# A change to a kernel

A Trainium2 kernel in raw Bass. Each change is traced through the code before it is run; then its result is given, and at the end why.

## The inputs

From the reference program:

~~~python
kernel_name = 'mk_xattn_seq_d2_seqx_r4_7a4cc7'
~~~

The reference program's inputs, by name, type and shape:

~~~text
x: float32 [2, 1024, 256]
ctx_768: float32 [2, 77, 192]
L0_xattn_wq1: float32 [256, 1024]
L0_xattn_wk1: float32 [256, 1024]
L0_xattn_wv1: float32 [256, 1024]
L0_xattn_wo1: float32 [1024, 256]
L0_xattn_bo1: float32 [256]
L0_xattn_wq2: float32 [256, 1024]
L0_xattn_wk2: float32 [192, 1024]
L0_xattn_wv2: float32 [192, 1024]
L0_xattn_wo2: float32 [1024, 256]
L0_xattn_bo2: float32 [256]
L0_xattn_w_ff1: float32 [256, 2048]
L0_xattn_b_ff1: float32 [2048]
L0_xattn_w_ff2: float32 [1024, 256]
L0_xattn_b_ff2: float32 [256]
L0_xattn_g1: float32 [256]
L0_xattn_b1: float32 [256]
L0_xattn_g2: float32 [256]
L0_xattn_b2: float32 [256]
L0_xattn_g3: float32 [256]
L0_xattn_b3: float32 [256]
L1_xattn_ln1_g: float32 [256]
L1_xattn_ln1_b: float32 [256]
L1_xattn_ln2_g: float32 [256]
L1_xattn_ln2_b: float32 [256]
L1_xattn_ln3_g: float32 [256]
L1_xattn_ln3_b: float32 [256]
L1_xattn_sa_wq: float32 [256, 1024]
L1_xattn_sa_wk: float32 [256, 1024]
L1_xattn_sa_wv: float32 [256, 1024]
L1_xattn_sa_wo: float32 [1024, 256]
L1_xattn_sa_bo: float32 [256]
L1_xattn_ca_wq: float32 [256, 1024]
L1_xattn_ca_wk: float32 [192, 1024]
L1_xattn_ca_wv: float32 [192, 1024]
L1_xattn_ca_wo: float32 [1024, 256]
L1_xattn_ca_bo: float32 [256]
L1_xattn_ff_w1: float32 [256, 2048]
L1_xattn_ff_b1: float32 [2048]
L1_xattn_ff_w2: float32 [1024, 256]
L1_xattn_ff_b2: float32 [256]
~~~

## The kernel

This version passes the check below. Parts that the changes do not touch are left out, as marked.

~~~python
import collections
from contextlib import ExitStack
import numpy as np
import concourse.bass as bass
from concourse import mybir
from concourse.alu_op_type import AluOpType as ALU
F32 = mybir.dt.float32
F16 = mybir.dt.float16
ACT = mybir.ActivationFunctionType
AX = mybir.AxisListType
P = 128
BATCH, TOKENS, DIM = 2, 1024, 256
LAYERS = 2
ROUNDS = LAYERS * BATCH
HEADS, DH = 16, 64
# ... lines 16 to 20 left out
TILES = TOKENS // P
KC = DIM // P
BLK = 512
BLKS = TOKENS // BLK
W_SCALE = 64.0
# ... lines 26 to 28 left out
VW = 2 * DH + 1
# ... lines 30 to 32 left out
PIECE = 1024
FF_CHUNKS = FF // P
PIECES = 10
GROUPS = TILES // 2
X_HEADS = HEADS // 2
X_HALF = X_HEADS * CTX
X_TILES = 5
# ... lines 40 to 44 left out
X_PARTS = [(i, h) for i in range(X_TILES) for h in range(X_HEADS)
# ... lines 46 to 49 left out
CTX_COLS = 186
def x_offset(i):
    return i * X_STRIDE % CTX
def x_parts(j):
    half, i = divmod(j, X_TILES)
    out = []
    for n, (tile, h) in enumerate(X_PARTS):
        if tile == i:
            tiles = [t for t, other in X_PARTS if other == h]
# ... lines 59 to 80 left out
HIGH = ("q", "k", "v", "merge", "ck", "cm", "cv")
# ... lines 82 to 87 left out
SCORE_RING, PEAK_RING, HIGH_RING = 2, 2, 1
# ... lines 89 to 95 left out
def maxima(par, head):
    first = [Step("arrive", 0, par, 0, 0)] if head == 0 else []
    tiles = [[Step("max", (t, h), par, head, 0) for h in range(BLKS)] for t in range(TILES)]
    tiles[0] = first + tiles[0]
    tiles[-1] = tiles[-1] + [Step("combine", 0, par, head, 0)]
    return tiles
def low(s, par, head):
# ... lines 103 to 109 left out
    par, last, first = pair % 2, pair == PAIRS - 1, pair == 0
    nxt, behind = (((par, 1), (1 - par, 0)), ((1 - par, 0), (1 - par, 1)))[head]
    prv = (par, 0) if head == 1 else (1 - par, 1)
    before = head == 1 or not first
    after = (1 - head) if last else 2
# ... lines 115 to 188 left out
ALL = collections.Counter(s.kind for s in STEPS)
HIGHS = sum(ALL[k] for k in HIGH)
class Pace:
# ... lines 192 to 195 left out
    def walk(self, do, until=None):
        while self.next < len(STEPS):
            s = STEPS[self.next]
            self.next += 1
            if s.kind == "mark":
                if s.step == until:
                    return
                continue
            if s.kind == "unit":
                self.unit = s.par, s.head
                self.at, self.units = self.units // 2, self.units + 1
            do(s, self.at + s.ahead)
            self.passed[s.kind] += 1
    def here(self, *kinds):
        return sum(self.passed[k] for k in kinds)
    def n(self, *kinds, times=1):
        return (self.round * sum(ALL[k] for k in kinds) + self.here(*kinds)) * times
# ... lines 213 to 216 left out
    def tiles(self, step):
# ... lines 218 to 224 left out
def build(nc, io):
    ctx = ExitStack()
    with ctx:
# ... lines 228 to 239 left out
        first_high = [work[1], work[3], four[0], four[1], work[1], work[3]]
# ... lines 241 to 243 left out
        def high_bank(n):
            return first_high[n] if n < len(first_high) else self_high
# ... lines 246 to 261 left out
        t32 = sb("t32", [P, 2, KC, 2 * P])
        hT = [sb(f"hT{i}", [P, KC, TOKENS], F16) for i in range(2)]
        cT = [[sb(f"cT{b}{i}", [P, 2, CTX_COLS], F16) for i in range(2)] for b in range(BATCH)]
# ... lines 265 to 277 left out
        kb = [[sb(f"kb{p}{i}", [P, TOKENS], F16) for i in range(2)] for p in range(2)]
# ... lines 279 to 285 left out
        o_nat = sb("o_nat", [P, 2, TILES, P])
        oT = [sb(f"oT{i}", [P, PAIRS, TOKENS], F16) for i in range(2)]
        x_next = prob32[:, 2:4, :].rearrange("p s (t d) -> p (s t) d", d=DIM)
        gelu32 = prob32[:, :, 0:BLK]
        inner32 = prob32[:, :, BLK:2 * BLK]
        kd = [sb(f"kd{i}", [P, 2 * CTX], F16) for i in range(2)]
        xv = sb("xv", [P, 2 * len(X_PARTS), VW], F16)
        mask = sb("mask", [P, len(X_PARTS)])
        spread_rows = sb("spread_rows", [P, X_HALF], F16)
        x_shift = sb("x_shift", [P, TILES, HEADS], F16)
# ... lines 296 to 302 stand in the diff
        ones_ready = sem("ones_ready")
        x_loaded = sem("x_loaded")
        next_loaded = sem("next_loaded")
        rows_loaded = sem("rows_loaded")
        ctx_loaded = sem("ctx_loaded")
        params_loaded = sem("params_loaded")
        ctx_high = sem("ctx_high")
        ctx_split = sem("ctx_split")
        raw_loaded = [sem(f"raw_loaded_{e}") for e in ("even", "odd")]
# ... lines 312 to 317 left out
        y_free = sem("y_free")
# ... lines 319 to 327 left out
        names = ("peak_full peak_free work_full work_high work_free scores_full exp_done refined polished probs_used "
# ... lines 329 to 349 left out
        x_stored = sem("x_stored")
        CREDIT = 1
        held = sem("held")
        block = ctx.enter_context(nc.Block())
        def hold(eng, sem_, value):
            eng.wait_ge(sem_, value)
            eng.sem_inc(held, 1)
        @block.sync
        def _(sp):
            fetched = [0]
            def fetch(g, kind, n):
                i, l = fetched[0], g // BATCH
                fetched[0] += 1
                e = i % 2
                if kind == "W":
                    dest, source = raw[e][:, :], io["pieces"][l * PIECES + n, :, :]
                else:
                    dest, source = raw[e][:, 0:6 * P], io["pairs"][(2 * l + (kind == "C")) * PAIRS + n, :, :]
                if i >= 2:
                    sp.wait_ge(raw_used[e], i // 2)
                sp.dma_start(dest, source).then_inc(raw_loaded[e], 16)
            def store(g):
                sp.wait_ge(y_free, (g + 1) * (3 * TILES) + 2)
                sp.dma_start(io["out"][g % BATCH, :, :].rearrange("(t p) d -> p t d", p=P),
                             x[:, :, :]).then_inc(x_stored, 16)
            def load_next(g):
                source = io["x"] if g < BATCH else io["out"]
                sp.dma_start(x_next, source[g % BATCH, :, :].rearrange("(t p) d -> p t d", p=P))\
                  .then_inc(next_loaded, 16)
            def load_rows(l):
                sp.dma_start(rows[:, :, :], io["rows"][bass.ds(l, 1), :, :]
                             .to_broadcast([P, 3, DIM])).then_inc(rows_loaded, 16)
            def attention(g):
                pace = Pace(g)
                source = io["x"] if g < BATCH else io["out"]
                def spread(which, step):
                    hold(sp, a.work_free, pace.n("take") + 1 + HIGH_RING)
                    if step.ahead:
                        sp.wait_ge(a.scores_full, pace.pairs(2 * TILES) + (CREDIT - 4 * TILES))
                    for head in range(2):
                        mine, others = [slice(r, r + DH) for r in (head * DH, (1 - head) * DH)]
                        up, low = [part[mine, :] for part in staged["qk".index(which)]]
                        qa_, qb_, ka_, kb_ = [t[step.par][head] for t in (qa, qb, ka, kb)]
                        if which == "q":
                            moves = [(qa_[mine, :], up), (qa_[others, :], up), (qb_[mine, :], low)]
                        else:
                            moves = [(ka_[mine, :], up), (ka_[others, :], low), (kb_[mine, :], up)]
                        for dest, source in moves:
                            sp.dma_start(dest, source).then_inc((a.head0_ready, a.head1_ready)[head], 16)
                def do(step, pair):
                    if step.kind == "fetch":
                        kind, n = step.step
                        if n < PAIRS:
                            fetch(g, kind, n)
                        elif g + 1 < ROUNDS:
                            fetch(g + 1, kind, n - PAIRS)
                    elif step.kind == "reload" and g:
                        sp.wait_ge(x_stored, g * 16 + CREDIT)
                        sp.dma_start(x[:, :, :], source[g % BATCH, :, :].rearrange("(t p) d -> p t d", p=P))\
                          .then_inc(x_loaded, 16)
                    elif step.kind == "take" and step.step == ("q", BLKS - 1):
                        spread("q", step)
                    elif step.kind == "take" and step.step == ("k", BLKS - 1):
                        spread("k", step)
                    elif step.kind == "shift":
                        sp.wait_ge(a.peak_free, pace.n(*PEAK) + 1 + PEAK_RING)
                        row = DH if step.head == 0 else 0
                        sp.dma_start(qb[step.par][step.head][row:row + 1, :]
                                     .rearrange("o (t c) -> o t c", t=TILES),
                                     shift_rows[:, :]).then_inc(a.row_ready, 16)
                pace.walk(do, "max0")
                if g:
                    store(g - 1)
                pace.walk(do)
            sp.sem_inc(x_stored, CREDIT)
            sp.sem_inc(a.head0_ready, CREDIT)
            sp.sem_inc(a.head1_ready, CREDIT)
            sp.sem_inc(a.row_ready, CREDIT)
            load_next(0)
            fetch(0, "S", 0)
            sp.dma_start(params[:, :, :], io["params"].rearrange("l p n -> p l n")).then_inc(params_loaded, 16)
            fetch(0, "C", 0)
            sp.dma_start(c32, io["ctx"][:, :]).then_inc(ctx_loaded, 16)
            sp.dma_start(x[:, :, :], io["x"][0, :, :].rearrange("(t p) d -> p t d", p=P)).then_inc(x_loaded, 16)
            load_rows(0)
            fetch(0, "S", 1)
            fetch(0, "W", 0)
            for g in range(ROUNDS):
                attention(g)
                for n in (8, 9):
                    fetch(g, "W", n)
                if g + 1 < ROUNDS:
                    hold(sp, y_full, g * (3 * TILES) + TILES + 1)
                    load_next(g + 1)
                for n in (6, 7):
                    fetch(g, "W", n)
                if g + 1 < ROUNDS:
                    fetch(g + 1, "S", 1)
                    fetch(g + 1, "W", 0)
# ... lines 449 to 456 stand in the diff
            pool.memset(eps[:, :], EPS).then_inc(consts_ready, 1)
            pool.memset(minus_half[:, :], -0.5).then_inc(consts_ready, 1)
            pool.memset(spread32, 1.0).then_inc(consts_ready, 1)
            pool.memset(mask_full, W_BACK).then_inc(consts_ready, 1)
            pool.wait_ge(consts_ready, 5)
            pool.affine_select(out=ident[:, :], in_=ident[:, :], compare_op=ALU.not_equal, fill=1.0,
                               base=0, pattern=[[-1, P]], channel_multiplier=1).then_inc(consts_ready, 1)
            pool.affine_select(out=spread32, in_=spread32, compare_op=ALU.is_ge, fill=0.0,
                               base=0, pattern=[[1, X_HALF]], channel_multiplier=-CTX).then_inc(consts_ready, 1)
            for n, (i, h) in enumerate(X_PARTS):
                before = i * X_STRIDE - h * CTX
                pool.affine_select(out=mask_full[:, n:n + 1], in_=mask_full[:, n:n + 1], compare_op=ALU.is_ge,
                                   fill=0.0, base=min(before, -1) if i else before, pattern=[[0, 1]],
                                   channel_multiplier=1).then_inc(consts_ready, 1)
            pool.wait_ge(consts_ready, 7 + len(X_PARTS))
            pool.tensor_copy(ident16[:, :], ident[:, :]).then_inc(consts_ready, 1)
            pool.affine_select(out=spread32, in_=spread32, compare_op=ALU.is_ge, fill=0.0,
                               base=CTX - 1, pattern=[[-1, X_HALF]], channel_multiplier=CTX)\
                .then_inc(consts_ready, 1)
            for n, (i, h) in enumerate(X_PARTS):
                pool.affine_select(out=mask[:, n:n + 1], in_=mask_full[:, n:n + 1], compare_op=ALU.is_ge,
                                   fill=0.0, base=(h + 1) * CTX - 1 - i * X_STRIDE, pattern=[[0, 1]],
                                   channel_multiplier=-1).then_inc(consts_ready, 1)
            pool.wait_ge(consts_ready, 9 + 2 * len(X_PARTS))
            pool.tensor_copy(spread_rows[:, :], spread32).then_inc(consts_ready, 1)
            splits = [0]
            def split(source, high, low, done):
# ... lines 484 to 486 left out
                hold(pool, raw_loaded[e], (i // 2 + 1) * 16)
                pool.tensor_scalar(high, source(e), W_SCALE, 1.0, ALU.mult, ALU.mult)
                pool.tensor_scalar(source(e), source(e), W_SCALE, 1.0, ALU.mult, ALU.mult)\
                    .then_inc(raw_scaled[e], 1)
                pool.wait_ge(raw_scaled[e], i // 2 + 1)
                pool.tensor_tensor(low, source(e), high, ALU.subtract).then_inc(raw_used[e], 1)
                pool.drain().then_inc(done, 1)
            def split_pair(kind):
                high, low = [wp[kind][:, part, :, :].rearrange("p s n -> p (s n)") for part in range(2)]
                split(lambda e: raw[e][:, 0:6 * P], high, low, self_split if kind == "S" else cross_split)
            def split_piece(n):
                at = n % 8
                high, low = [w[:, at * PIECE:(at + 1) * PIECE] for w in wide]
                split(lambda e: raw[e][:, :], high, low, piece_split)
            def norm(index, p):
                two = slice(2 * p, 2 * p + 2)
                pool.wait_ge(moments_ready, index * TILES + 2 * (p + 1))
                pool.tensor_tensor(var_eps[:, two], mean_var[:, two, 1], eps[:, :], ALU.add)\
                    .then_inc(var_ready, 1)
                pool.wait_ge(var_ready, index * GROUPS + (p + 1))
                pool.tensor_tensor(rstd[:, two], var_eps[:, two], minus_half[:, :], ALU.pow)\
                    .then_inc(rstd_ready, 1)
            def add_bias(index, row):
                if row:
                    pool.wait_ge(norm_ready, index * TILES + TILES)
                else:
                    hold(pool, rows_loaded, (index // (3 * BATCH) + 1) * 16)
# ... lines 514 to 517 left out
            def attention(g):
                pace = Pace(g)
                def do(step, pair):
                    if step.kind == "split":
                        kind, n = step.step
                        if kind == "W":
                            if g and n == 0:
                                hold(pool, y_full, g * (3 * TILES) - TILES)
                            elif g and n == 2:
                                hold(pool, up_full, g * (BLKS * FF_CHUNKS))
                            split_piece(n)
                        elif n < PAIRS or g + 1 < ROUNDS:
                            hold(pool, a.work_full, pace.n(*HIGH))
                            split_pair(kind)
                    elif step.kind == "bias":
                        add_bias(g * 3, 0)
                    elif step.kind == "polish":
                        slot = pace.slot(step)
                        pool.wait_ge(a.exp_done, pace.tiles(step) + SCORE_RING)
                        pool.tensor_tensor(prob[1][:, slot, :], prob32[:, slot, :],
                                           prob[0][:, slot, :], ALU.subtract).then_inc(a.polished, 1)
                pace.walk(do)
            def cross(g):
                def polish(n):
                    slot = n % X_RING
                    pool.wait_ge(xexp_done, g * X_ALL + n + 1)
                    pool.tensor_tensor(prob[1][0:X_ROWS, slot, :], prob32[0:X_ROWS, slot, :],
                                       prob[0][0:X_ROWS, slot, :], ALU.subtract).then_inc(xpolished, 1)
                for n in range(X_ALL):
                    if x_by_pool(n):
                        polish(n)
                    if n == 1:
                        add_bias(g * 3 + 1, 1)
                    elif n == 3:
                        hold(pool, y_full, g * (3 * TILES) + TILES)
# ... lines 553 to 563 stand in the diff
                    norm(g * 3 + 1, p)
                cross(g)
                for p in range(GROUPS):
                    norm(g * 3 + 2, p)
                add_bias(g * 3 + 2, 2)
                if g + 1 < ROUNDS:
                    for p in range(GROUPS):
                        norm(g * 3 + 3, p)
                hold(pool, xscores_full, (g + 1) * X_ALL)
# ... lines 573 to 575 left out
        def _(pe):
            pe.sem_inc(a.scores_full, CREDIT)
# ... lines 578 to 582 left out
            def attention(g):
                pace = Pace(g)
                b = g % BATCH
                def bank():
                    n = pace.here(*HIGH)
                    if n >= len(first_high):
                        pe.wait_ge(a.work_free, pace.n(*HIGH) + HIGH_RING)
                    elif n >= 4:
                        pe.wait_ge(a.work_free, pace.n(*HIGH) - 3 + HIGH_RING)
# ... lines 592 to 599 left out
                def do(step, pair):
# ... lines 601 to 603 left out
                    elif step.kind in ("q", "k"):
                        if pace.here("start") == 1:
                            pe.wait_ge(norm_split, g * 3 * GROUPS + 2 * (s + 1))
                        out = bank()
                        for c in range(KC):
                            last = three(out[:, :], weight("S", c, 0 if step.kind == "q" else 2),
# ... lines 610 to 612 left out
                    elif step.kind == "v":
                        out = bank()
                        for i in range(4):
                            t = 4 * s + i
                            for c in range(KC):
                                last = three(out[:, i * P:(i + 1) * P],
                                             [hT[part][:, c, t * P:(t + 1) * P] for part in range(2)],
                                             weight("S", c, 3), c == 0, c == KC - 1)
                        last.then_inc(a.work_full, 1)
                    elif step.kind == "ck":
                        pe.wait_ge(cross_split, pace.n("ck") + 1)
                        out = bank()
                        for c in range(2):
                            last = three(out[:, 0:CTX], weight("C", c, 2),
                                         [cT[b][part][:, c, 0:CTX] for part in range(2)], c == 0, c == 1)
                        last.then_inc(a.work_full, 1)
                    elif step.kind == "cm":
                        out = bank()
                        for c in range(KC):
                            last = three(out[:, c * 2 * CTX:(c + 1) * 2 * CTX], weight("C", c, 0),
                                         [kd[part][:, :] for part in range(2)], True, True)
                        last.then_inc(a.work_full, 1)
                    elif step.kind == "cv":
                        out = bank()
                        for k, i in enumerate(sorted({i for i, h in X_PARTS if h // 2 == pair % HALF})):
                            cols = slice(x_offset(i), x_offset(i) + X_ROWS)
                            for c in range(2):
                                last = three(out[0:X_ROWS, k * P:(k + 1) * P],
                                             [cT[b][part][:, c, cols] for part in range(2)],
                                             weight("C", c, 3), c == 0, c == 1)
                        last.then_inc(a.work_full, 1)
                    elif step.kind == "arrive":
                        pe.wait_ge(a.head0_ready, pace.n("arrive", times=8 * MOVES) + (8 * MOVES + CREDIT))
                    elif step.kind == "max":
                        if head == 1 and s == (0, 0):
                            pe.wait_ge(a.head1_ready, pace.n("arrive", times=8 * MOVES) + CREDIT)
                        out = next_peak()
                        t, h = s
                        pe.matmul(out[:, :], qa[par][head][:, t * P:(t + 1) * P],
                                  ka[par][head][:, h * BLK:(h + 1) * BLK], start=True, stop=True)\
                            .then_inc(a.peak_full, 1)
                    elif step.kind == "shift":
                        out = next_peak()
                        pe.wait_ge(a.shift_combined, pace.n("shift") + 1)
                        pe.transpose(out[0:TILES, 0:P // 2].bitcast(F16), shift16[:, :], ident16[:, :])\
# ... lines 658 to 664 stand in the diff
                        out = scores[pace.here("score") % SCORE_RING]
                        q = slice(s // KEY_STEPS * BLK, (s // KEY_STEPS + 1) * BLK)
                        parts = [(slice(k * P, (k + 1) * P), slice(i * BLK, (i + 1) * BLK))
                                 for i in range(2) for k in (2 * (s % KEY_STEPS) + i,)]
                        for keys, at in parts:
                            pe.matmul(out[:, at], ka[par][head][:, keys], qa[par][head][:, q],
                                      start=True, stop=False)
                        if s == 0:
                            pe.wait_ge(a.row_ready, pace.n("unit", times=16) + CREDIT)
                        rows_ = slice(0, DH + 1) if head == 0 else slice(0, P)
                        for keys, at in parts:
                            last = pe.matmul(out[:, at], kb[par][head][rows_, keys],
                                             qb[par][head][rows_, q], start=False, stop=True)
                        last.then_inc(a.scores_full, 1)
                    elif step.kind == "value":
# ... lines 680 to 684 left out
                        for i, k in enumerate([2 * (s % KEY_STEPS) + i for i in range(2)]):
                            v = vals[par][:, k, head, :]
                            for t in range(HALF):
                                out = self_outs[:, t * OUT_W:(t + 1) * OUT_W]
                                cols = slice(i * BLK + t * P, i * BLK + (t + 1) * P)
                                p_hi, p_lo = [prob[n][:, slot, cols] for n in range(2)]
                                pe.matmul(out, p_hi, v[:, DH:VW], start=(first and i == 0 and t == 0),
                                          stop=False, skip_group_check=True)
                                pe.matmul(out[:, 0:DH], p_hi, v[:, 0:DH], start=False, stop=False,
                                          skip_group_check=True)
                                last = pe.matmul(out, p_lo, v[:, DH:VW], start=False,
                                                 stop=(k == TILES - 1), skip_group_check=True)
                        last.then_inc(a.probs_used, 1)
                    elif step.kind == "merge":
                        out = bank()
                        pe.wait_ge(a.outs_free, pace.n("merge", times=2) + (4 if s == 0 else 3))
                        for i in range(HALF):
                            last = pe.transpose(out[:, i * P:(i + 1) * P], o_nat[:, par, s * HALF + i, :],
                                                ident[:, :])
                        last.then_inc(a.work_full, 1)
                return lambda until=None: pace.walk(do, until)
            def project(index, t, w, merges=None, last_merge=None):
                out = y_bank(index, t)
                pe.wait_ge(y_free, index * TILES + (t + 1))
                for c in range(PAIRS):
                    if merges is not None:
                        pe.wait_ge(xmerge_free, merges + c)
                    if last_merge is not None and c == PAIRS - 1:
                        pe.wait_ge(a.work_free, last_merge)
# ... lines 714 to 718 left out
            def turn(index, p):
                pe.wait_ge(norm_ready, index * TILES + 2 * (p + 1))
                if index or p >= 2:
                    pe.wait_ge(turned_out, index * GROUPS + (p - 1))
# ... lines 723 to 727 left out
            def cross(g, walk):
# ... lines 729 to 743 left out
                def peak(t, group):
                    h0, n = PEAK_GROUPS[group]
                    if group == 0 and t % 2 == 0:
                        pe.wait_ge(turned_out, (index + 1) * GROUPS + t // 2 + 1)
# ... lines 748 to 762 left out
                def score(n, beside):
                    block_, d = divmod(n, X_STEPS)
                    q = slice(block_ * BLK, (block_ + 1) * BLK)
                    if n == 0:
                        pe.wait_ge(y_free, index * TILES + TILES + 2)
                    if n >= 2:
                        pe.wait_ge(xexp_done, g * X_ALL + n - 1)
                    if d == 0:
                        pe.wait_ge(norm_split, (index + 1) * GROUPS + 2 * (block_ + 1))
                    for i in range(2):
                        half, tile = divmod(2 * d + i, X_TILES)
# ... lines 774 to 783 left out
                    for i in range(2):
                        half, tile = divmod(2 * d + i, X_TILES)
# ... lines 786 to 789 left out
                def value(n):
# ... lines 791 to 794 left out
                    if n == 0:
                        pe.wait_ge(turned_out, (index + 2) * GROUPS)
# ... lines 797 to 880 left out
            def feed_forward(g, ahead):
# ... lines 882 to 884 left out
                for n in range(BLKS * FF_CHUNKS):
                    s, m = divmod(n, FF_CHUNKS)
                    if m == 0:
                        pe.wait_ge(norm_split, index * GROUPS + 2 * (s + 1))
                    if n == 1:
                        pe.wait_ge(y_free, index * TILES + 2)
                    pe.wait_ge(inner_ready, base + (n + 1))
                    for half in (1, 0):
                        out = four[2 * ((n + 1) % 2) + half]
                        for c in range(KC):
                            at = (2 + 2 * c + half) * PIECE + m * P
# ... lines 896 to 911 left out
                marks = {1: ["q1 k1"], 2: ["v0"], 3: ["v1"], 4: ["max0", "max1"], 5: ["max2", "max3"],
                         6: ["max4", "max5"], 7: ["max6", "max7"]}
                for t in range(TILES):
                    if t == 0:
                        pe.wait_ge(inner_ready, base + BLKS * FF_CHUNKS + 1)
                    if t % HALF == 0:
                        pe.wait_ge(inner_low, base + (t // HALF + 1) * FF_CHUNKS)
                    project(index, t, 6)
                    if ahead:
# ... lines 921 to 931 stand in the diff
                feed_forward(g, walk)
        @block.scalar
        def _(act):
            act.sem_inc(a.exp_done, SCORE_RING)
            def attention(g):
                pace = Pace(g)
                def bank():
                    act.wait_ge(a.work_full, pace.n(*HIGH) + 1)
                    return high_bank(pace.here(*HIGH))
                def do(step, pair):
                    par, head, s = step.par, step.head, step.step
                    if step.kind == "start":
                        act.wait_ge(a.head0_ready, pace.pairs(8 * MOVES) + CREDIT)
                        act.wait_ge(a.head1_ready, pace.pairs(8 * MOVES) + CREDIT)
# ... lines 946 to 950 left out
                    elif step.kind == "v":
# ... lines 952 to 954 left out
                        act.activation(vals[par][:, 4 * s:4 * (s + 1), :, DH:2 * DH],
                                       out[:, :].rearrange("p (t h d) -> p t h d", h=2, d=DH),
# ... lines 957 to 961 left out
                    elif step.kind == "ck":
                        out = bank()
                        for h in range(2):
                            mine = slice(h * DH, (h + 1) * DH)
# ... lines 966 to 973 left out
                    elif step.kind == "cv":
                        out = bank()
                        mine = [(n, i, h) for n, (i, h) in enumerate(X_PARTS) if h // 2 == pair % HALF]
                        for n, i, h in mine:
                            at = (i - mine[0][1]) * P + h % 2 * DH
                            last = act.activation(xv[0:X_ROWS, pair // HALF * len(X_PARTS) + n, DH:2 * DH],
                                                  out[0:X_ROWS, at:at + DH], ACT.Identity,
                                                  scale=mask[0:X_ROWS, n:n + 1])
                        last.then_inc(a.work_high, 1)
                    elif step.kind == "score":
                        n = pace.here("score")
                        source = scores[n % SCORE_RING][:, :]
                        act.wait_ge(a.scores_full, pace.n("score") + (1 + CREDIT))
# ... lines 987 to 990 left out
                return lambda until=None: pace.walk(do, until)
            def norm(index, p, chunks=range(KC)):
                k, l = index % 3, index // (3 * BATCH)
                if 0 in chunks:
                    act.wait_ge(turned_full, index * GROUPS + (p + 1))
                    if index or p >= 2:
                        act.wait_ge(norm_split, index * GROUPS + (p - 1))
                for c in chunks:
                    source = turn_bank(index, p)[:, 2 * c * P:2 * (c + 1) * P]
                    gain = params[:, l, 2 * k * KC + c:2 * k * KC + c + 1]
                    bias = params[:, l, (2 * k + 1) * KC + c:(2 * k + 1) * KC + c + 1]
                    act.activation(hT[0][:, c, 2 * p * P:2 * (p + 1) * P], source, ACT.Identity,
                                   bias=bias, scale=gain)
                    last = act.activation(t32[:, p % 2, c, :], source, ACT.Identity,
                                          bias=bias, scale=gain)
                if KC - 1 in chunks:
                    last.then_inc(turned_out, 1)
# ... lines 1008 to 1031 left out
            def feed_forward(g, ahead):
                index, l = g * 3 + 2, g // BATCH
                base = g * (BLKS * FF_CHUNKS)
                def high(n):
# ... lines 1036 to 1039 left out
                for n in range(BLKS * FF_CHUNKS):
# ... lines 1041 to 1046 left out
                    if n < 2:
                        norm(index, n + 2)
                    if n:
                        high(n - 1)
                    if ahead and 8 <= n < 12:
                        norm(index + 1, (n - 8) // 2, [n % 2])
                    elif ahead and n == 13:
                        ahead("q0")
                    elif ahead and n == 14:
                        ahead("k0")
                high(BLKS * FF_CHUNKS - 1)
# ... lines 1058 to 1074 stand in the diff
                    norm(g * 3 + 1, p)
                cross(g)
                for p in range(2):
                    norm(g * 3 + 2, p)
                walk = attention(g + 1) if g + 1 < ROUNDS else None
                feed_forward(g, walk)
        @block.vector
        def _(dve):
            for p in range(2):
                dve.memset(kb[p][0][DH:DH + 1, :], 1.0)
                for t in (kb, qb):
# ... lines 1086 to 1106 stand in the diff
            dve.sem_inc(a.work_free, HIGH_RING)
            dve.sem_inc(a.outs_free, 1)
            def attention(g):
                pace = Pace(g)
                def next_peak():
                    dve.wait_ge(a.peak_full, pace.n(*PEAK) + 1)
                    return self_peaks[pace.here(*PEAK) % PEAK_RING]
                def do(step, pair):
                    par, head, s = step.par, step.head, step.step
                    kind = step.kind
                    if kind in HIGH:
# ... lines 1118 to 1122 left out
                    if kind in ("q", "k"):
                        parts = staged["qk".index(kind)]
                        cols = slice(s * BLK, (s + 1) * BLK)
                        dve.scalar_tensor_tensor(out=parts[1][:, cols], in0=out[:, :],
                                                 scalar=Q_BACK if kind == "q" else W_BACK,
                                                 in1=parts[0][:, cols], op0=ALU.mult, op1=ALU.subtract)\
                           .then_inc(a.work_free, 1)
                    elif kind == "v":
                        v = vals[par][:, :, :, :].rearrange("p t h w -> p (t h) w")[:, 8 * s:8 * (s + 1), :]
                        dve.scalar_tensor_tensor(out=v[:, :, 0:DH],
                                                 in0=out[:, :].rearrange("p (n d) -> p n d", d=DH),
                                                 scalar=W_BACK, in1=v[:, :, DH:2 * DH],
                                                 op0=ALU.mult, op1=ALU.subtract).then_inc(a.work_free, 1)
                    elif kind == "merge":
                        upper, lower = [oT[i][:, pair, s * BLK:(s + 1) * BLK] for i in range(2)]
                        dve.tensor_tensor(lower, out[:, :], upper, ALU.subtract).then_inc(a.work_free, 1)
                    elif kind == "ck":
                        for h in range(2):
                            mine, cols = slice(h * DH, (h + 1) * DH), slice(h * CTX, (h + 1) * CTX)
                            last = dve.scalar_tensor_tensor(out=kd[1][mine, cols], in0=out[mine, 0:CTX],
                                                            scalar=W_BACK, in1=kd[0][mine, cols],
                                                            op0=ALU.mult, op1=ALU.subtract)
                        last.then_inc(a.work_free, 1)
                    elif kind == "cm":
                        upper, lower = [m[:, :, pair * 2 * CTX:(pair + 1) * 2 * CTX] for m in m_all]
                        dve.scalar_tensor_tensor(out=lower,
                                                 in0=out[:, 0:4 * CTX].rearrange("p (c n) -> p c n", c=KC),
                                                 scalar=W_BACK, in1=upper, op0=ALU.mult, op1=ALU.subtract)\
                           .then_inc(a.work_free, 1)
                    elif kind == "cv":
                        mine = [(n, i, h) for n, (i, h) in enumerate(X_PARTS) if h // 2 == pair % HALF]
                        for n, i, h in mine:
                            at = (i - mine[0][1]) * P + h % 2 * DH
                            v = xv[0:X_ROWS, pair // HALF * len(X_PARTS) + n, :]
                            last = dve.scalar_tensor_tensor(out=v[:, 0:DH], in0=out[0:X_ROWS, at:at + DH],
                                                            scalar=mask[0:X_ROWS, n:n + 1], in1=v[:, DH:2 * DH],
                                                            op0=ALU.mult, op1=ALU.subtract)
                        last.then_inc(a.work_free, 1)
# ... lines 1161 to 1171 left out
                    elif step.kind == "shift":
                        out = next_peak()
                        dve.wait_ge(a.row_ready, pace.n("shift", times=16) + CREDIT)
                        dve.tensor_copy(shift_rows[:, :], out[0:TILES, 0:P // 2].bitcast(F16))\
                           .then_inc(a.peak_free, 1)
                    elif step.kind == "refine":
                        slot = pace.slot(step)
                        dve.wait_ge(a.exp_done, pace.tiles(step) + SCORE_RING)
                        dve.tensor_tensor(prob[1][:, slot, :], prob32[:, slot, :],
                                          prob[0][:, slot, :], ALU.subtract).then_inc(a.refined, 1)
                    elif step.kind == "gather":
# ... lines 1183 to 1185 left out
                        dve.reciprocal(inverse, view[:, :, DH]).then_inc(a.inverse_ready, 1)
                        dve.wait_ge(a.inverse_ready, pace.n("gather") + 1)
                        dve.tensor_tensor(o_nat[:, par, s * HALF:(s + 1) * HALF, head * DH:(head + 1) * DH],
                                          view[:, :, 0:DH], inverse.unsqueeze(2).to_broadcast([P, HALF, DH]),
                                          ALU.mult).then_inc(a.outs_free, 1)
# ... lines 1191 to 1198 left out
            def normalise(index, p):
                source = x if index % 3 else x_next
                dve.wait_ge(rstd_ready, index * GROUPS + (p + 1))
                if index or p >= 2:
                    dve.wait_ge(turned_full, index * GROUPS + (p - 1))
                for t in (2 * p, 2 * p + 1):
                    dve.tensor_scalar(xn[:, t % 4, :], source[:, t, :], mean_var[:, t, 0:1], rstd[:, t:t + 1],
                                      ALU.subtract, ALU.mult).then_inc(norm_ready, 1)
            def split(index, p):
                dve.wait_ge(turned_out, index * GROUPS + (p + 1))
# ... lines 1209 to 1211 left out
            def take_y(index, t):
                dve.wait_ge(y_full, index * TILES + (t + 1))
                dve.scalar_tensor_tensor(out=x[:, t, :], in0=y_bank(index, t), scalar=W_BACK,
                                         in1=x[:, t, :], op0=ALU.mult, op1=ALU.add).then_inc(y_free, 1)
            def moments_of(index, p):
                dve.wait_ge(y_free, (index - 1) * TILES + (2 * (p + 1) + 2))
                moments(index, p)
            def cross(g, walk):
# ... lines 1220 to 1238 left out
                def refine(n):
                    slot = n % X_RING
                    dve.wait_ge(xexp_done, g * X_ALL + n + 1)
                    dve.tensor_tensor(prob[1][0:X_ROWS, slot, :], prob32[0:X_ROWS, slot, :],
                                      prob[0][0:X_ROWS, slot, :], ALU.subtract).then_inc(xrefined, 1)
                def gather(n):
                    block_, d = divmod(n, X_STEPS)
                    for h in x_ended(d):
# ... lines 1247 to 1250 left out
                        dve.reciprocal(inverse, view[:, :, DH]).then_inc(xinverse, 1)
# ... lines 1252 to 1254 left out
                        dve.tensor_tensor(o_nat[:, s % 2, at:at + HALF, h % 2 * DH:(h % 2 + 1) * DH],
                                          view[:, :, 0:DH], inverse.unsqueeze(2).to_broadcast([P, HALF, DH]),
                                          ALU.mult).then_inc(xouts_free, 1)
                def merge(block_, pair):
                    dve.wait_ge(xmerge_high, g * len(X_MERGES) + done["merge"] + 1)
                    upper, lower = [oT[i][:, pair, block_ * BLK:(block_ + 1) * BLK] for i in range(2)]
                    dve.tensor_tensor(lower, x_high[:, :], upper, ALU.subtract).then_inc(xmerge_free, 1)
                    done["merge"] += 1
                walk("merge0")
                dve.wait_ge(bias_added, index + (1 + CREDIT))
# ... lines 1265 to 1308 left out
                dve.wait_ge(bias_added, index + (2 + CREDIT))
# ... lines 1310 to 1332 left out
            def feed_forward(g, ahead):
                index, l = g * 3 + 2, g // BATCH
                dve.tensor_scalar(bias_a[:, :], params[:, l, 6 * KC:6 * KC + FF_CHUNKS], W_SCALE, None, ALU.mult)\
# ... lines 1336 to 1338 left out
                def low(n):
                    s, m = divmod(n, FF_CHUNKS)
                    cols = slice(s * BLK, (s + 1) * BLK)
                    dve.wait_ge(inner_high, base + (n + 1))
                    dve.scalar_tensor_tensor(out=oT[1][:, m, cols], in0=inner32[:, n % 2, :], scalar=W_BACK,
                                             in1=oT[0][:, m, cols], op0=ALU.mult, op1=ALU.subtract)\
                       .then_inc(inner_low, 1)
                for n in range(BLKS * FF_CHUNKS):
# ... lines 1347 to 1350 left out
                    dve.scalar_tensor_tensor(out=inner32[:, n % 2, :], in0=four[2 * ((n + 1) % 2)],
                                             scalar=bias_a[:, m:m + 1], in1=gelu32[:, n % 2, :],
                                             op0=ALU.add, op1=ALU.mult).then_inc(inner_ready, 1)
                    if n < 2:
                        split(index, n + 2)
                    if n:
                        low(n - 1)
                    if ahead and 2 <= n < 6:
                        if n == 2:
                            hold(dve, next_loaded, (g + 2) * 16)
# ... lines 1361 to 1369 left out
                        ahead("k0")
                low(BLKS * FF_CHUNKS - 1)
                dve.wait_ge(bias_added, index + (1 + CREDIT))
                marks = {1: ["q1 k1"], 2: ["v0"], 3: ["v1"], 4: ["max0", "max1"], 5: ["max2", "max3"],
                         6: ["max4", "max5"], 7: ["max6", "max7"]}
                for t in range(TILES):
                    if ahead and t < 2:
                        split(index + 1, t + 2)
                    take_y(index, t)
# ... lines 1379 to 1384 stand in the diff
                    moments(0, p)
                if 1 <= p <= GROUPS:
                    normalise(0, p - 1)
                if p >= 2:
# ... lines 1389 to 1394 stand in the diff
                feed_forward(g, walk)
def kernel(**inputs):
    import concourse.bacc as bacc
    from concourse.bass_utils import run_bass_kernel_spmd
    def both(a, b):
        return np.stack([np.asarray(inputs[f"L0_xattn_{a}"]), np.asarray(inputs[f"L1_xattn_{b}"])])
    turned = np.asarray(inputs["ctx_768"]).transpose(0, 2, 1)[:, :, np.arange(CTX_COLS) % CTX]
    padded = np.zeros((BATCH, 2 * P, CTX_COLS), turned.dtype)
    padded[:, :CTX_DIM] = turned
    arrays = {
        "x": np.asarray(inputs["x"]),
        "ctx": padded.reshape(BATCH, 2, P, CTX_COLS).transpose(2, 0, 1, 3).reshape(P, -1),
# ... lines 1407 to 1432 left out
    io, feed = {}, {}
    for name, a in arrays.items():
        feed[f"in_{name}"] = np.ascontiguousarray(a)
        io[name] = nc.dram_tensor(f"in_{name}", a.shape, mybir.dt.from_np(a.dtype), kind="ExternalInput").ap()
    io["out"] = nc.dram_tensor("out_x", (BATCH, TOKENS, DIM), F32, kind="ExternalOutput").ap()
    build(nc, io)
    result = run_bass_kernel_spmd(nc, [feed], core_ids=[0])
    return result.results[0]["out_x"]
~~~

## The check

Each version is built for the chip and then run in the instruction-level simulator with its race detector on. The run must end, and the outputs must be finite and agree with the reference within bounds. A version can fail by a data race, a semaphore race, a deadlock, NaN or inf, wrong values, a read of memory that it has not written, or a refusal by the build. The simulator fills memory that was never written with NaN and refuses most reads of bytes that still belong to an earlier tile.

## Change 1, to the kernel above

~~~diff
--- before.py
+++ after.py
@@ -296,7 +296,7 @@
         x_rows = qa[0]
         spread32 = prob32[:, 0, 0:X_HALF]
         mask_full = prob32[:, 1, 0:len(X_PARTS)]
-        c32 = t32[:, :, :, :].rearrange("p a b c -> p (a b c)")[:, 0:BATCH * 2 * CTX_COLS]
+        c32 = o_nat[:, :, :, :].rearrange("p a b c -> p (a b c)")[:, 0:BATCH * 2 * CTX_COLS]
         def o_part(s, t):
             return o_nat[:, s % 2, (s // 2 % 2) * HALF + t, :]
         consts_ready = sem("consts_ready")
@@ -449,8 +449,12 @@
                     if (g + 1) % BATCH == 0:
                         sp.wait_ge(bias_added, (g + 1) * 3 + CREDIT)
                         load_rows((g + 1) // BATCH)
-            store(ROUNDS - 1)
-            sp.wait_ge(x_stored, ROUNDS * 16 + CREDIT)
+            for p in range(GROUPS):
+                sp.wait_ge(y_free, (ROUNDS * 3 - 1) * TILES + 2 * (p + 1) + 2)
+                tiles = slice(2 * p, 2 * (p + 1))
+                sp.dma_start(io["out"][(ROUNDS - 1) % BATCH, 2 * p * P:2 * (p + 1) * P, :]
+                             .rearrange("(t p) d -> p t d", p=P), x[:, tiles, :]).then_inc(x_stored, 16)
+            sp.wait_ge(x_stored, (ROUNDS - 1 + GROUPS) * 16 + CREDIT)
         @block.gpsimd
         def _(pool):
             pool.memset(ident[:, :], 0.0).then_inc(consts_ready, 1)
@@ -553,11 +557,11 @@
                         split_piece(8)
                     elif n == 6:
                         split_piece(9)
-            split_pair("S")
-            split_pair("C")
             pool.sem_inc(bias_added, CREDIT)
             for p in range(GROUPS):
                 norm(0, p)
+            split_pair("S")
+            split_pair("C")
             for g in range(ROUNDS):
                 attention(g)
                 for p in range(GROUPS):
@@ -658,7 +662,7 @@
                           .then_inc(a.peak_full, 1)
                     elif step.kind == "score":
                         if pace.here("score") == 0:
-                            pe.wait_ge(a.work_free, pace.n(*HIGH) + HIGH_RING)
+                            pe.wait_ge(a.work_free, g * HIGHS + len(first_high) + HIGH_RING)
                         elif pace.here("score") == 1 and g:
                             pe.wait_ge(y_free, g * (3 * TILES) + 2)
                         pe.wait_ge(a.exp_done, pace.n("score") + 1)
@@ -921,11 +925,12 @@
                         for name in marks.get(t, []):
                             ahead(name)
             pe.wait_ge(consts_ready, 10 + 2 * len(X_PARTS))
-            pe.wait_ge(ones_ready, 2)
-            hold(pe, ctx_split, 1)
             for p in range(GROUPS):
                 turn(0, p)
             walk = attention(0)
+            walk("v1")
+            pe.wait_ge(ones_ready, 2)
+            hold(pe, ctx_split, 1)
             for g in range(ROUNDS):
                 cross(g, walk)
                 walk = attention(g + 1) if g + 1 < ROUNDS else None
@@ -1058,17 +1063,18 @@
                 if ahead:
                     norm(index + 1, 2)
                     norm(index + 1, 3)
-            act.wait_ge(ctx_loaded, 16)
+            act.wait_ge(consts_ready, 10 + 2 * len(X_PARTS))
+            act.wait_ge(params_loaded, 16)
+            for p in range(GROUPS):
+                norm(0, p)
+            walk = attention(0)
+            walk("v1")
+            hold(act, ctx_loaded, 16)
             for b in range(BATCH):
                 for part in range(2):
                     cols = slice((2 * b + part) * CTX_COLS, (2 * b + part + 1) * CTX_COLS)
                     act.activation(cT[b][0][:, part, :], c32[:, cols], ACT.Copy).then_inc(ctx_high, 1)
             hold(act, ctx_split, 1)
-            act.wait_ge(consts_ready, 10 + 2 * len(X_PARTS))
-            act.wait_ge(params_loaded, 16)
-            for p in range(GROUPS):
-                norm(0, p)
-            walk = attention(0)
             for g in range(ROUNDS):
                 walk()
                 for p in range(GROUPS):
@@ -1086,21 +1092,6 @@
                     dve.memset(t[p][1][0:DH, :], 0.0)
                 dve.memset(vals[p][:, :, :, 2 * DH:VW], 1.0)
                 dve.memset(kd[p][:, :], 0.0)
-            dve.drain().then_inc(ones_ready, 1)
-            dve.wait_ge(ones_ready, 1)
-            for p in range(2):
-                dve.memset(kb[p][1][0:1, :], 1.0)
-            dve.wait_ge(ctx_high, 2 * BATCH)
-            for b in range(BATCH):
-                high, low = [t[:, :, :].rearrange("p c n -> p (c n)") for t in cT[b]]
-                last = dve.tensor_tensor(low, c32[:, 2 * b * CTX_COLS:2 * (b + 1) * CTX_COLS], high, ALU.subtract)
-            last.then_inc(ctx_split, 1)
-            dve.wait_ge(consts_ready, 10 + 2 * len(X_PARTS))
-            for half in range(2):
-                dve.tensor_scalar(xv[:, half * len(X_PARTS):(half + 1) * len(X_PARTS), 2 * DH], mask[:, :],
-                                  W_SCALE, None, ALU.mult)
-            dve.drain().then_inc(ones_ready, 1)
-            dve.wait_ge(ones_ready, 2)
             dve.sem_inc(y_free, 2)
             dve.sem_inc(inner_ready, 2)
             dve.sem_inc(a.peak_free, PEAK_RING)
@@ -1379,6 +1370,7 @@
                     if ahead:
                         for name in marks.get(t, []):
                             ahead(name)
+            dve.wait_ge(consts_ready, 10 + 2 * len(X_PARTS))
             hold(dve, next_loaded, 16)
             for p in range(GROUPS + 2):
                 if p < GROUPS:
@@ -1389,6 +1381,21 @@
                     split(0, p - 2)
             hold(dve, params_loaded, 16)
             walk = attention(0)
+            walk("v1")
+            dve.drain().then_inc(ones_ready, 1)
+            dve.wait_ge(ones_ready, 1)
+            for p in range(2):
+                dve.memset(kb[p][1][0:1, :], 1.0)
+            hold(dve, ctx_high, 2 * BATCH)
+            for b in range(BATCH):
+                high, low = [t[:, :, :].rearrange("p c n -> p (c n)") for t in cT[b]]
+                last = dve.tensor_tensor(low, c32[:, 2 * b * CTX_COLS:2 * (b + 1) * CTX_COLS], high, ALU.subtract)
+            last.then_inc(ctx_split, 1)
+            for half in range(2):
+                dve.tensor_scalar(xv[:, half * len(X_PARTS):(half + 1) * len(X_PARTS), 2 * DH], mask[:, :],
+                                  W_SCALE, None, ALU.mult)
+            dve.drain().then_inc(ones_ready, 1)
+            dve.wait_ge(ones_ready, 2)
             for g in range(ROUNDS):
                 cross(g, walk)
                 walk = attention(g + 1) if g + 1 < ROUNDS else None
~~~

### Trace

1. Hunks in order.
 - `c32` becomes a view of `o_nat` instead of `t32`.
 - SP's last `store` is split into four two-tile DMAs, waiting on `y_free` and incrementing `x_stored`.
 - Pool runs `norm(0, p)` before `split_pair("S")` and `split_pair("C")`.
 - PE's first `score` waits `work_free` for a fixed count.
 - PE moves the `ones_ready` and `ctx_split` waits behind `walk("v1")`.
 - ACT moves its context copies behind `norm(0, p)` and `walk("v1")`.
 - DVE drops its block (drain, row memset, context subtract, `xv` column). It returns after `walk("v1")`, with the `consts_ready` wait moved ahead of the moments.

2. `c32` size. `BATCH * 2 * CTX_COLS` is 2·2·186 = 744 fp32. `o_nat` is `[P, 2, TILES, P]`, that is 2·8·128 = 2048 fp32 per partition, so the slice fits. No allocation grows. The DMA writes all 744 columns, and readers use `(2b+part)*186` up to 744.

3. Who else touches those `o_nat` bytes early? The DMA follows only `load_next`, two fetches with i = 0 and 1 (no `raw_used` wait) and `params`, so it is issued at once. ACT reads after `hold(act, ctx_loaded, 16)`. DVE reads after `hold(dve, ctx_high, 2 * BATCH)`, with four increments, one per activation, so the DMA is ordered for DVE through ACT. The first printed overwrite of `o_nat` is DVE's `gather`, which DVE issues after the subtract, and `ctx_high` has already covered ACT's reads. PE's `merge` transposes come after `outs_free`. Nothing printed writes `o_nat` before that. The old hazard, ACT `norm` writing `t32` over the context, is gone with the alias.

4. Does `walk("v1")` consume anything the moved block prepares? The marks run q0, k0, "q1 k1", v0, v1, then max0, and `first_high` has six banks, matching six high steps. The `STEPS` construction is left out, so mark positions rest on those lists.
 - PE for q, k, v reads `hT` and `weight("S", ...)`; neither comes from the block.
 - ACT and DVE for q and k write `staged`; for v they write `vals` columns 0:128. The memset covers column 2·DH = 128 alone, so they are disjoint.
 - `ck` is the first reader of `cT`, and `max`/`score` the first of `qa`, `ka`, `kb`; on PE these follow `ones_ready >= 2` and `ctx_split >= 1`.

5. SP's `spread` may now run before the row memset. For head 1, `mine` is 64:128, so `kb_[mine, :]` is rows 64 to 127, while `kb[p][1][0:1, :]` is row 0. For head 0, `mine` is 0:64, and the one-row is 64. `qb` head 1 rows 0:64 are zeroed, and only the shift DMA writes row 0 there. That DMA waits `peak_free` at n+1+PEAK_RING, an increment that DVE issues after its drain. No pair of overlapping writes is left unordered.

6. DVE's credits (`y_free`, `inner_ready`, `peak_free`, `work_free`, `outs_free`) now come without a drain between them and the first memsets. Could a consumer treat a credit as proof that the memsets are done? The visible consumers use credits to write PSUM banks. Readers of memset rows wait `ones_ready` 2, which follows both drains; the Trainium skill says that a drain waits for the engine to go fully idle. The row-0 overwrite of the zeroed rows is still behind `dve.wait_ge(ones_ready, 1)`.

7. Deadlock at start. DVE: `consts_ready` 10+2n comes from Pool alone. Counting the ident memset, four memsets, two selects, n, copy, select, n, copy gives 10+2n. Then `next_loaded` is the first DMA. Pool's `norm(0, p)` waits `moments_ready` from DVE, which needs no split. PE `turn` needs `norm_ready`, ACT `norm` needs `turned_full`, and for p = 2 it needs `norm_split` 1, which DVE gives in its loop at `split(0, p - 2)`. After the norms Pool does both splits; its inputs S0 and C0 were issued without waits. SP's `fetch(0, "S", 1)` waits `raw_used[0]` 1, later than before but reached.

8. The first walk. PE q0 waits `norm_split` 2. Its fifth bank (n=4) waits `work_free` 4−3+1 = 2, which is credit 1 plus one take; n=5 waits 3. DVE takes inside its own `walk("v1")`, after ACT's high part. SP's `spread("q")` wants 2+1+1 = 4, meaning three takes; DVE delivers six. Then ACT makes `ctx_high` 4 and waits `ctx_split`; DVE has left its walk and waits `ctx_high`; PE waits `ones_ready` and `ctx_split`. The chain is SP, ACT, DVE, then PE and ACT, with no return edge. Does moving the splits behind the norms break the `splits` counter? The order S then C is kept, so `e` and the `raw_loaded` counts agree.

9. The first `score` wait. Old value: `round*HIGHS + here + 1`; new: `g*HIGHS + 6 + 1`. For g = 0 it is 7, all of q0 to v1 taken. `HIGHS` is a module name, and `here` is at least 6 because v1 precedes the max steps, so the new value is no larger than before and cannot hang. Which bank could be left busy? Only banks of high steps 7 onward, and `high_bank` returns `self_high` for those. That bank is used beside running scores in every later unit without a wait in `score`, so overlap would already have been needed to be excluded by the layout; the PSUM layout itself is left out.

10. Did that wait also guard `prob32` at g ≥ 1, where the feed-forward's `inner32` and `gelu32` live? DVE's `low(last)` precedes `take_y`, and v0 and v1 are taken at t = 2 and 3, after it. So the sixth `work_free` of the round follows the last `inner32` read. Score 1 keeps `y_free` at g·24+2. Whether score 0's bank meets a `y_bank` is not printed; the existing split of waits puts the `y_free` guard on score 1 alone.

11. Final store. DVE's credit is 2 and `take_y(11, t)` brings `y_free` to 2+88+t+1. For p = 0 the wait is 11·8+2+2 = 92, reached at t = 1; for p = 3 it is 98, reached at t = 7. Each DMA reads two tiles whose adds are complete, while DVE writes other tiles. The DRAM rows `2p*P:2(p+1)*P` are 256, rearranged to t = 2, matching `x[:, tiles, :]`. `x_stored`: store(0), (1), (2) give 48, plus credit 1 plus 4·16 = 113, and the wait is (3+4)·16+1 = 113. Four DMAs share one semaphore, but only the full sum is waited for; the last earlier wait, 49 at g = 3's reload, came before they were issued.

12. Operand legality: every moved instruction keeps its engine, and the new `c32` is SBUF fp32, contiguous, partitions from dim 0. `hold` adds only an increment of `held`, on which no printed line waits.

13. Weighing: no fault followed to failure. The riskiest new access is the context data in `o_nat` against `gather`, closed by `hold(dve, ctx_high, 2 * BATCH)` and, for DVE's own subtract, by the drain behind it. Next is the weaker score wait, which rests partly on the unseen bank layout. The forecast is a pass, with a PSUM conflict at the first score as the residual risk.

Verdict before the run: it passes the check (chance of passing: 82 in 100).

### Result

The version passed the check. It also gave the right result on a Trainium2 chip.

## Why change 1 passed

A near version failed with a data race:

~~~text
RaceCondition: Single-core race (core 0)
WRITE(t32) without proper synchronization with prior op WRITE(t32) that updates ctx_loaded to 16, but this WRITE only waited on ctx_loaded >= 0. The prior op is SDMA packets on HWDGE queue of SP (qSPDynamicHW) engines 0,1,2,3,4,5,6,7,8,9,10,11,12,13,14,15 (#4 on engine 0).
Prior Instruction I-60 :  SP DMACopy out=[dt.float32@t32_set:[[1024, 128], [1, 744]]] in=[dt.float32@in_ctx_set:[[744, 128], [1, 744]]] queue=qSPDynamicHW mode=Copy oob_is_err=True cce_op=AluOpType.bypass single_packet=False ant_dge_precooked=True  update:S[ctx_loaded]+=16
[cut]
~~~

From that version to this one:

~~~diff
--- before.py
+++ after.py
@@ -297,5 +297,5 @@
         spread32 = prob32[:, 0, 0:X_HALF]
         mask_full = prob32[:, 1, 0:len(X_PARTS)]
-        c32 = t32[:, :, :, :].rearrange("p a b c -> p (a b c)")[:, 0:BATCH * 2 * CTX_COLS]
+        c32 = o_nat[:, :, :, :].rearrange("p a b c -> p (a b c)")[:, 0:BATCH * 2 * CTX_COLS]
         def o_part(s, t):
             return o_nat[:, s % 2, (s // 2 % 2) * HALF + t, :]
~~~

The context staging view `c32` could most easily have broken. SP starts its DMA early, and ACT now reaches `hold(act, ctx_loaded, 16)` only after `norm(0, p)` and `walk("v1")`. Each of those norms writes `t32[:, p % 2, c, :]`.

In the near version `c32` was the first 744 of the 1024 fp32 columns of `t32`. Norms p = 0 and p = 1 cover all 1024, so they write over bytes that the DMA may still be filling. The message says so: a `WRITE(t32)` that "only waited on ctx_loaded >= 0" against I-60, the `DMACopy` into `t32`. The second write is likely an ACT norm activation; the shown part does not name it.

The line that holds is `c32 = o_nat[:, :, :, :]...`. `o_nat` has 2048 fp32 columns, and its first printed writer is DVE's `gather`, issued after `hold(dve, ctx_high, 2 * BATCH)`. That wait needs four increments, one per ACT copy, and the copies themselves follow `ctx_loaded`. So the DMA and ACT's reads precede the overwrite, and the drain behind DVE's subtract puts that read before it too.

The deciding rule comes from the message and agrees with the DMA skill page: data has landed only once the full semaphore increment has arrived, so that wait or a chain from it orders an overlapping write behind the DMA.

The trace in hindsight. The forecast was right, by the real cause. Step 3 decided it: it names "ACT `norm` writing `t32` over the context" as the hazard that the new alias removes, and orders `gather` behind `ctx_high`. The near version's race confirms that hazard.

Recounted: 744 columns of 2048, 10+2n constants, `work_free` 2 and 3 for the fifth and sixth banks, `y_free` 92 and 98, `x_stored` 48+1+64 = 113.

Steps 4 and 8 rest on left-out `STEPS`; steps 9 and 10 rest on the left-out PSUM layout, and step 9's argument that `self_high` is safe beside scores is a guess. The pass settles for the simulator that the looser first-`score` wait and the first walk neither race nor hang; the chip run showed only a right result.

To carry over. When a wait on a DMA is moved later on an engine, list every write that now runs before it and check that none touches the DMA's destination, including through an alias such as a staging view of a working buffer.
